# First-segment hidden activations staged in SBUF, their low half computed on GpSimd, and most weight low halves moved to VectorE

A Trainium2 kernel in raw Bass, reviewed for correctness before it was run.

## The reference

~~~python
import numpy as np
import jax
import jax.numpy as jnp
def _softmax(x, axis=-1):
    return jax.nn.softmax(x, axis=axis)
def _gelu(x):
    return jax.nn.gelu(x, approximate=True)
def _silu(x):
    return jax.nn.silu(x)
def _sigmoid(x):
    return jax.nn.sigmoid(x)
def _layernorm(x, axis=-1, eps=1e-05):
    m = jnp.mean(x, axis=axis, keepdims=True)
    v = jnp.var(x, axis=axis, keepdims=True)
    return (x - m) / jnp.sqrt(v + eps)
def _scatter_add(tgt, idx, src, axis=0):
    return tgt.at[idx].add(src)
def _segment_sum(src, seg, n):
    return jax.ops.segment_sum(src, seg, n)
kernel_name = 'mk_macaron_d1_jaxref_r8_c6a4de'
def setup_inputs(seed: int=0):
    np.random.seed(seed)
    _w = jnp.asarray
    def _L0_attn_setup():
        import jax, jax.numpy as jnp
        import numpy as np
        EPS = 1e-05
        NUM_HEADS = 16
        def _linear_attention(x, Wq, Wk, Wv, Wo, bo):
            B, L, E = x.shape
            H = NUM_HEADS
            D = E // H
            q = (x @ Wq.T).reshape(B, L, H, D)
            k = (x @ Wk.T).reshape(B, L, H, D)
            v = (x @ Wv.T).reshape(B, L, H, D)
            phi_q = jax.nn.elu(q) + 1.0
            phi_k = jax.nn.elu(k) + 1.0
            pq = jnp.moveaxis(phi_q, 1, 0)
            pk = jnp.moveaxis(phi_k, 1, 0)
            vt = jnp.moveaxis(v, 1, 0)
            S0 = jnp.zeros((B, H, D, D), x.dtype)
            z0 = jnp.zeros((B, H, D), x.dtype)
            def step(carry, inp):
                S, z = carry
                pq_t, pk_t, v_t = inp
                S = S + pk_t[..., :, None] * v_t[..., None, :]
                z = z + pk_t
                num = jnp.einsum('bhd,bhde->bhe', pq_t, S)
                den = jnp.sum(pq_t * z, axis=-1, keepdims=True) + EPS
                return ((S, z), num / den)
            (_, _), out = jax.lax.scan(step, (S0, z0), (pq, pk, vt))
            out = jnp.moveaxis(out, 0, 1).reshape(B, L, E)
            return out @ Wo.T + bo
        key = jax.random.key(seed)
        ks = jax.random.split(key, 6)
        B, L, E = (4, 512, 128)
        s = 1.0 / np.sqrt(E)
        return {'x': jax.random.normal(ks[0], (B, L, E), jnp.float32), 'Wq': jax.random.normal(ks[1], (E, E), jnp.float32) * s, 'Wk': jax.random.normal(ks[2], (E, E), jnp.float32) * s, 'Wv': jax.random.normal(ks[3], (E, E), jnp.float32) * s, 'Wo': jax.random.normal(ks[4], (E, E), jnp.float32) * s, 'bo': jnp.zeros((E,), jnp.float32)}
    _L0_attn_in = _L0_attn_setup()
    def _L0_ffn_setup():
        import jax, jax.numpy as jnp
        import numpy as np
        NUM_EXPERTS = 8
        HIDDEN = 128
        FFN = 512
        BATCH = 2
        SEQ = 256
        key = jax.random.key(seed)
        k_x, k_g, k_u, k_d = jax.random.split(key, 4)
        scale_in = 1.0 / np.sqrt(HIDDEN)
        scale_mid = 1.0 / np.sqrt(FFN)
        return {'hidden_states': jax.random.normal(k_x, (BATCH, SEQ, HIDDEN), dtype=jnp.float32), 'Wg': jax.random.normal(k_g, (NUM_EXPERTS, HIDDEN, FFN), dtype=jnp.float32) * scale_in, 'Wu': jax.random.normal(k_u, (NUM_EXPERTS, HIDDEN, FFN), dtype=jnp.float32) * scale_in, 'Wd': jax.random.normal(k_d, (NUM_EXPERTS, FFN, HIDDEN), dtype=jnp.float32) * scale_mid}
    _L0_ffn_in = _L0_ffn_setup()
    _d = {'L0_attn_x': _L0_attn_in['x'], 'L0_attn_Wq': _L0_attn_in['Wq'], 'L0_attn_Wk': _L0_attn_in['Wk'], 'L0_attn_Wv': _L0_attn_in['Wv'], 'L0_attn_Wo': _L0_attn_in['Wo'], 'L0_attn_bo': _L0_attn_in['bo'], 'L0_ffn_Wg': _L0_ffn_in['Wg'], 'L0_ffn_Wu': _L0_ffn_in['Wu'], 'L0_ffn_Wd': _L0_ffn_in['Wd']}
    _x0 = _d['L0_attn_x']
    _d['L0_attn_x'] = jax.random.normal(jax.random.fold_in(jax.random.key(seed), 1), (8, 1024, 128), dtype=_x0.dtype)
    del _x0
    return _d
def reference(L0_attn_x, L0_attn_Wq, L0_attn_Wk, L0_attn_Wv, L0_attn_Wo, L0_attn_bo, L0_ffn_Wg, L0_ffn_Wu, L0_ffn_Wd):
    def _L0_attn_ref(x, Wq, Wk, Wv, Wo, bo):
        import jax, jax.numpy as jnp
        import numpy as np
        EPS = 1e-05
        NUM_HEADS = 16
        def _linear_attention(x, Wq, Wk, Wv, Wo, bo):
            B, L, E = x.shape
            H = NUM_HEADS
            D = E // H
            q = (x @ Wq.T).reshape(B, L, H, D)
            k = (x @ Wk.T).reshape(B, L, H, D)
            v = (x @ Wv.T).reshape(B, L, H, D)
            phi_q = jax.nn.elu(q) + 1.0
            phi_k = jax.nn.elu(k) + 1.0
            pq = jnp.moveaxis(phi_q, 1, 0)
            pk = jnp.moveaxis(phi_k, 1, 0)
            vt = jnp.moveaxis(v, 1, 0)
            S0 = jnp.zeros((B, H, D, D), x.dtype)
            z0 = jnp.zeros((B, H, D), x.dtype)
            def step(carry, inp):
                S, z = carry
                pq_t, pk_t, v_t = inp
                S = S + pk_t[..., :, None] * v_t[..., None, :]
                z = z + pk_t
                num = jnp.einsum('bhd,bhde->bhe', pq_t, S)
                den = jnp.sum(pq_t * z, axis=-1, keepdims=True) + EPS
                return ((S, z), num / den)
            (_, _), out = jax.lax.scan(step, (S0, z0), (pq, pk, vt))
            out = jnp.moveaxis(out, 0, 1).reshape(B, L, E)
            return out @ Wo.T + bo
        return _linear_attention(x, Wq, Wk, Wv, Wo, bo)
    def _L0_ffn_ref(hidden_states, Wg, Wu, Wd):
        import jax, jax.numpy as jnp
        import numpy as np
        NUM_EXPERTS = 8
        HIDDEN = 128
        FFN = 512
        BATCH = 2
        SEQ = 256
        B, S, H = hidden_states.shape
        x = hidden_states.reshape(-1, H)
        def expert_step(acc, w):
            wg, wu, wd = w
            h = jax.nn.silu(x @ wg) * (x @ wu)
            return (acc + h @ wd, None)
        acc, _ = jax.lax.scan(expert_step, jnp.zeros_like(x), (Wg, Wu, Wd))
        return acc.reshape(B, S, H)
    x = L0_attn_x
    x = x + 0.5 * _L0_ffn_ref(_layernorm(x, axis=-1), L0_ffn_Wg, L0_ffn_Wu, L0_ffn_Wd)
    x = x + _L0_attn_ref(_layernorm(x, axis=-1), L0_attn_Wq, L0_attn_Wk, L0_attn_Wv, L0_attn_Wo, L0_attn_bo)
    x = x + 0.5 * _L0_ffn_ref(_layernorm(x, axis=-1), L0_ffn_Wg, L0_ffn_Wu, L0_ffn_Wd)
    return x
_drawn_inputs = setup_inputs
def setup_inputs(seed=0):
    import zlib
    import numpy as np
    out = dict(_drawn_inputs(seed))
    spreads = {'L0_attn_bo': (0.0, 0.1)}
    factors = {'L0_attn_Wq': 4.188}
    for name, (base, spread) in spreads.items():
        noise = np.random.default_rng([zlib.crc32(name.encode()), seed]).standard_normal(out[name].shape)
        drawn = base * np.exp(spread * noise) if base else spread * noise
        out[name] = jnp.asarray(drawn.astype(out[name].dtype))
    for name, factor in factors.items():
        out[name] = (out[name] * factor).astype(out[name].dtype)
    return out
~~~

## The kernel before

This version passed the check below.

Parts that the change does not touch are left out, as marked.

~~~python
from collections import defaultdict
from contextlib import ExitStack
import concourse.bass as bass
from concourse import mybir
P = 128
F32 = mybir.dt.float32
F16 = mybir.dt.float16
I32 = mybir.dt.int32
ALU = mybir.AluOpType
ACT = mybir.ActivationFunctionType
AX = mybir.AxisListType
LN_EPS = 1e-5
ATT_EPS = 1e-5
HEADS = 16
W_EXP = 4
MIN_EXP = 40
H_EXP = 2 * (7 + W_EXP + 1) - 15
EXP_MASK = 0x7F800000
LAG = 4
PACE = 10
ATT_STEP = 102
NORM_LEAD = 18
SPARE = 680
def macaron_program(nc, x_d, wq_d, wk_d, wv_d, wo_d, bo_d, wg_d, wu_d, wd_d, out_d):
    B, L, E = x_d.shape
    X, _, FF = wg_d.shape
    D = E // HEADS
    T = 512
    TT = T // P
    BB = L // T
    NB = B * BB
    SL = FF // P
    NC = X * SL
    NP = 4
    NU_A = NC // NP
    assert E == P and BB == 2 and FF % P == 0 and L % T == 0 and X % NP == 0
    MAXIMA = [(0, "w_scale", 1), (0, "w_max", (0, 2)), (1, "w_max", (0, 3)), (2, "w_max", (1, 1)), (3, "w_max", (1, 2)),
              (4, "w_max", (1, 3)), (4, "w_diag", 2), (5, "w_scale", 2),
              (8, "w_max", (2, 1)), (9, "w_max", (2, 2)), (10, "w_max", (2, 3)), (10, "w_diag", 3), (11, "w_scale", 3),
              (14, "h_scales", 0)]
    WARM = (22, 4, 9)
    AHEAD = 11
    SPREADS = [(0, 1), (7, 2), (13, 3)]
    LATE = {("d", 0): 1, ("g", 2): 6, ("u", 2): 7, ("d", 2): 11}
    VECTOR_LOW = {("d", 0): 2, ("g", 2): 7, ("u", 2): 7}
    order = [(1, 0), (1, 1), (1, 2), (1, 3), (2, 0), (1, 4), (2, 1), (1, 5), (2, 2), (1, 6), (1, 7)]
    order += [(2, b) for b in range(3, B)]
    segs = [(f, b * BB + j) for f, b in order for j in range(BB)]
    seg_of = {fb: s for s, fb in enumerate(segs)}
    NS = len(segs)
    NU = NS * NC
    assert B == 8 and len(seg_of) == 2 * NB
    pe_at, act_at, dve_at, pool_at, sp_at = (defaultdict(list) for _ in range(5))
    load, pair, held = defaultdict(int), {}, {}
    def room(t, n):
        share = {t: min(n, SPARE - load[t])}
        if share[t] < min(n, 192):
            return None
        while sum(share.values()) < n:
            t += 1
            share[t] = min(n - sum(share.values()), SPARE)
            if load[t] + share[t] > SPARE:
                return None
        return share
    def vector(t, kind, i, n, two=False):
        while True:
            share = room(t, n)
            if share and not (two and any(pair.get(u) == "pool" for u in share)):
                break
            t += 1
        for u, part in share.items():
            load[u] += part
            if two:
                pair[u] = "dve"
        dve_at[t].append((kind, i))
        end = max(share)
        return end + (SPARE - load[end] < 192)
    def gpsimd(t, kind, i, units):
        while any(t + k in pair for k in range(units)):
            t += 1
        pair.update({t + k: "pool" for k in range(units)})
        pool_at[t].append((kind, i))
        return t + units
    def take(t, kind, i, then=None):
        while t in held or t + 1 in held or (then and room(t + 1, T + 64) is None):
            t += 1
        held[t] = held[t + 1] = (kind, i)
        pe_at[t].append((kind, i))
        if then:
            vector(t + 1, then, i, T + 64)
        return t
    normed = {"": 0, "att_": 0}
    def layer_norm(t, i, of):
        t = vector(t, of + "stats", i, SPARE)
        t = vector(t, of + "aggr", i, SPARE // 2)
        pool_at[t].append((of + "rstd", i))
        t = vector(t + 2, of + "shift", i, 64)
        t = max(t, normed[of])
        for j in range(TT):
            act_at[t + j].append((of + "norm", TT * i + j))
        act_at[t + TT].append((of + "hi", i))
        t = vector(t + TT + 1, of + "lo", i, T + 64)
        sp_at[t].append((of + "T", i))
        normed[of] = t
        return t + 1
    for x in range(X):
        for w, lead in (("g", -4), ("u", -3), ("d", 1)):
            t = LATE.get((w, x), SL * x + lead)
            if x or w == "d":
                act_at[t].append(("w" + w + "_hi", x))
                if (w, x) in VECTOR_LOW:
                    dve_at[VECTOR_LOW[w, x]].append(("w" + w + "_lo", x))
                    load[VECTOR_LOW[w, x]] += SPARE
                else:
                    pool_at[t].append(("w" + w + "_lo", x))
    for t, kind, i in MAXIMA:
        dve_at[t].append((kind, i))
        load[t] += SPARE
    for t, i in SPREADS:
        held[t - 1] = held[t] = ("spread", i)
        pe_at[t].append(("spread", i))
    def blocks_of(b):
        return range(b * BB, (b + 1) * BB)
    for s, (f, blk) in enumerate(segs):
        if s:
            layer_norm(NC * s - NORM_LEAD, s, "")
        if s == 0:
            take(NU_A + LAG + 1, "out_T", 0, "resid")
        t = take(NC * (s + 1) + LAG + 1, "out_T", s + 1, "resid")
        if f == 2:
            sp_at[t + 2].append(("out", s + 1))
    t = NC // 2
    for i, w in enumerate("qkvo"):
        t = take(t + 2, "watt_T", i)
# ... lines 135 to 140 left out
    def att_head(b, at):
        for j, a in enumerate(blocks_of(b)):
            t = layer_norm(max(at + 8 * j, NC * (seg_of[1, a] + 1) + LAG + 4), a, "att_")
            gpsimd(t, "x_bias", a, 1)
            t = take(t + 3, "proj_k", a)
# ... lines 146 to 150 left out
        t += 2
        while (t - LAG + 4) % NC < 8 or any(load[t + k] or act_at[t + k] for k in range(1, 4)):
            t += 1
        act_at[t].append(("exp", b))
        load.update({t + k: SPARE for k in range(1, 4)})
        exp_at.append(t)
        t += 4
# ... lines 158 to 164 left out
        for a in blocks_of(b):
            t = vector(t, "z_scan", a, 2 * T + 64, True)
            z = gpsimd(t, "q_z", a, 1)
        return begin, z
    def att_rounds(b, stored, t, before, rounds):
        begin = v = max(stored + 2, rounds)
# ... lines 171 to 193 left out
        for a in blocks_of(b):
            t = take(t + 1, "wo", a, "att_resid")
        assert t + 2 <= NC * seg_of[2, b * BB] - NORM_LEAD
        return t, u
    exp_at, heads, ends = [], [], (0, 0)
    for b in range(B + 1):
        if b < B:
            heads.append(att_head(b, NC + LAG + 4 + ATT_STEP * b))
        if b:
            ends = att_rounds(b - 1, *heads[b - 1], *ends)
    FIRST, LAST = -1, NU + LAG + 8
    down_in = defaultdict(list)
    later = {}
    for n in range(NU):
        later[n + LAG] = n + LAG + (n % NC == 0 or n == NU_A)
    for t in exp_at:
        later.update({t - 3: t + 1, t - 2: t + 1, t - 1: t + 2, t: t + 2})
    for n in range(NU):
        down_in[max(later[n + LAG], max(down_in, default=0))].append(n)
    consumer = {"norm_T": "lo", "out_T": "resid", "proj_k": "k_evac", "proj_q": "q_evac",
# ... lines 214 to 218 left out
    with ExitStack() as ctx:
        def sb(name, shape, dt=F32):
            return ctx.enter_context(nc.sbuf_tensor(name, shape, dt))
        wg_hi, wg_lo = sb("wg_hi", [P, NC * P], F16), sb("wg_lo", [P, NC * P], F16)
        wu_hi, wu_lo = sb("wu_hi", [P, NC * P], F16), sb("wu_lo", [P, NC * P], F16)
        wd_hi, wd_lo = sb("wd_hi", [P, NC * P], F16), sb("wd_lo", [P, NC * P], F16)
        x_tok = sb("x_tok", [P, NB * TT, E])
        n_raw = NC * P
        NR = 3
        names = [("k_act", L), ("k_lin", L), ("q_act", L), ("q_lin", L), ("v_T", 2 * L), ("rden", L), ("num", L),
                 ("k_rep", NR * L), ("q_rep", NR * L), ("kv", NR * L)]
        arena = sb("arena", [P, max(3 * n_raw, sum(n for _, n in names))])
        raw_g, raw_u, raw_d = (arena[:, i * n_raw:(i + 1) * n_raw] for i in range(3))
        part, at = {}, 0
        for name, n in names:
            part[name] = arena[:, at:at + n]
            at += n
        ka, kl, qa, ql = part["k_act"], part["k_lin"], part["q_act"], part["q_lin"]
        v_T, rden, num = part["v_T"], part["rden"], part["num"]
        def ring(name, i):
            return part[name][:, i % NR * L:(i % NR + 1) * L]
        silu_sb = sb("silu_sb", [P, 3, T])
        NH = 8
        h_hi, h_lo = sb("h_hi", [P, NH, T], F16), sb("h_lo", [P, NH, T], F16)
        down_sb = sb("down_sb", [P, T])
        NX = 2
        xn, xa = sb("xn", [P, NX, 2, T], F16), sb("xa", [P, BB, 2, T], F16)
        xn_hi, xn_lo, xa_hi, xa_lo = xn[:, :, 0, :], xn[:, :, 1, :], xa[:, :, 0, :], xa[:, :, 1, :]
        xn_tok = sb("xn_tok", [P, 2, T])
        half_tok = sb("half_tok", [P, 4, 2, T], F16)
        stats = sb("stats", [P, 4, TT, 6])
        mean_var = sb("mean_var", [P, 4, TT, 2])
        var_eps, rstd = sb("var_eps", [P, 4, TT]), sb("rstd", [P, 4, TT])
        shift = sb("shift", [P, 4, TT])
        minus_half = sb("minus_half", [P, TT])
        ident, ones = sb("ident", [P, P]), sb("ones", [P, P])
        max_diag = sb("max_diag", [P, 2, P])
        watt_raw = [sb(f"w{w}_raw", [P, P]) for w in "qkvo"]
        watt_t = [sb(f"w{w}_T", [P, P]) for w in "qkvo"]
        watt_hi = [sb(f"w{w}_hi", [P, P], F16) for w in "qkv"]
# ... lines 259 to 264 left out
        def col(i):
            return scal[:, i:i + 1]
        def cells(j, k, m=1):
            return scal[:, 9 * j + k:9 * j + k + m]
        amax_row, amax_all, pow2, scale, unscale = ([cells(j, k) for k in range(9)] for j in range(5))
        G, U, DN, Q, K, V = (0, 2), (1, 3), (4, 5), 6, 7, 8
        h_first, h_scale, gu_unscale = [col(45), col(46)], [col(47), col(48)], [col(49), col(50)]
        out_scale, out_rec = [col(51), col(52), col(53)], col(54)
        def group(n):
            return int(n % NC >= NU_A)
        raw_of = (raw_g, raw_u, raw_d)
        def piece(w, i):
            return raw_of[w][:, i * n_raw // NP:(i + 1) * n_raw // NP]
        psum = [ctx.enter_context(nc.psum_tensor(f"bank{i}", [P, T], F32)) for i in range(8)]
        NG, NUP = 3, 3
        gate_ps, up_ps, down_ps, misc_ps = psum[0:3], psum[3:6], psum[6], psum[7]
        rep_d = nc.dram_tensor("rep_scratch", (B, 2, P, L), F32, kind="Internal").ap()
        term_d = nc.dram_tensor("term_scratch", (B, D, P, P), F32, kind="Internal").ap()
        rden_d = nc.dram_tensor("rden_scratch", (B, HEADS, L), F32, kind="Internal").ap()
        sems = {}
        def sem(name):
            if name not in sems:
                sems[name] = ctx.enter_context(nc.semaphore(name))
            return sems[name]
        x_rows = x_d.rearrange("b l e -> (b l) e")
        out_rows = out_d.rearrange("b l e -> (b l) e")
        def block_rows(rows, blk):
            return rows[blk * T:(blk + 1) * T, :].rearrange("(t p) e -> p t e", p=P)
        def x_block(blk):
            return x_tok[:, blk * TT:(blk + 1) * TT, :]
        def x_flat(blk):
            return x_block(blk).rearrange("p t e -> p (t e)")
        def cols(j, n=T):
            return slice(j * n, (j + 1) * n)
        def by_vector(w, x):
            return x == 0 and w != "d" or (w, x) in VECTOR_LOW
        def low_of(w, x):
            return sem(f"w{w}_lo" if by_vector(w, x) else f"w{w}_lo_pool")
        def low_count(w, x):
            return sum(by_vector(w, y) == by_vector(w, x) for y in range(x + 1))
        SPREAD = [(0, 2), (4, 1), (2, 2), (5, 1)]
        def added(r):
            return BB * (r // D * (D - 1) + r % D)
        block = ctx.enter_context(nc.Block())
        @block.sync
        def _(sp):
# ... lines 311 to 332 left out
            for n in range(FIRST, LAST):
                for kind, i in sp_at[n]:
                    if kind == "T":
                        sp.wait_ge(sem("lo"), i + 1)
                        if i >= NX:
                            sp.wait_ge(sem("up"), NC * (i - NX + 1))
                        sp.dma_start_transpose(xn[:, i % NX, :, :].rearrange("p h (t q) -> p (h t) q", q=P),
                                               half_tok[:, i % 2, :, :].rearrange("p h n -> p (h n)")
# ... lines 341 to 391 left out
        def _(pe):
# ... lines 393 to 408 left out
            def gate(n):
                s, c = divmod(n, NC)
                i, bank = s % NX, gate_ps[n % NG]
                if n == 0:
                    pe.wait_ge(sem("lo"), 1)
                elif c == 0:
                    pe.wait_ge(sem(f"xn_T{i}"), 16 * ((s - 1) // NX + 1 if i else s // NX))
                if s == 0 and c % SL == 0:
                    pe.wait_ge(low_of("g", c // SL), low_count("g", c // SL))
                if n >= NG:
                    pe.wait_ge(sem("silu"), n - NG + 1)
                pe.matmul(bank[:, :], wg_hi[:, cols(c, P)], xn_hi[:, i, :], start=True, stop=False)
                pe.matmul(bank[:, :], wg_hi[:, cols(c, P)], xn_lo[:, i, :], start=False, stop=False)
                pe.matmul(bank[:, :], wg_lo[:, cols(c, P)], xn_hi[:, i, :], start=False, stop=True).then_inc(sem("gate"), 1)
            def up(n):
                s, c = divmod(n, NC)
                i, bank = s % NX, up_ps[n % NUP]
                if s == 0 and c % SL == 0:
                    pe.wait_ge(low_of("u", c // SL), low_count("u", c // SL))
                if n >= NUP:
                    pe.wait_ge(sem("h_lo"), n - NUP + 1)
                pe.matmul(bank[:, :], wu_hi[:, cols(c, P)], xn_hi[:, i, :], start=True, stop=False)
                pe.matmul(bank[:, :], wu_hi[:, cols(c, P)], xn_lo[:, i, :], start=False, stop=False)
                pe.matmul(bank[:, :], wu_lo[:, cols(c, P)], xn_hi[:, i, :], start=False, stop=True).then_inc(sem("up"), 1)
            def down(n):
                s, c = divmod(n, NC)
                i = n % NH
                pe.wait_ge(sem("h_lo"), n + 1)
                if s == 0 and c % SL == 0:
                    pe.wait_ge(low_of("d", c // SL), low_count("d", c // SL))
                if n == NU_A or c == 0 and s:
                    pe.wait_ge(sem("down_evac"), s + 1)
                first, last = c == 0 or n == NU_A, c == NC - 1 or n == NU_A - 1
                pe.matmul(down_ps[:, :], wd_lo[:, cols(c, P)], h_hi[:, i, :], start=first, stop=False)
                pe.matmul(down_ps[:, :], wd_hi[:, cols(c, P)], h_hi[:, i, :], start=False, stop=False)
                pe.matmul(down_ps[:, :], wd_hi[:, cols(c, P)], h_lo[:, i, :], start=False, stop=last
                          ).then_inc(sem("down"), 1)
            def project(w, j):
                pe.matmul(misc_ps[:, :], watt_hi[w][:, :], xa_hi[:, j, :], start=True, stop=False)
                pe.matmul(misc_ps[:, :], watt_hi[w][:, :], xa_lo[:, j, :], start=False, stop=False)
                return pe.matmul(misc_ps[:, :], watt_lo[w][:, :], xa_hi[:, j, :], start=False, stop=True)
            def idle(k):
                for _ in range(k):
                    pe.matmul(gate_ps[0][:, 0:P], ones[:, :], ones[:, :], start=True, stop=True)
            pe.wait_ge(sem("pool_half"), 1)
            idle(WARM[0])
# ... lines 455 to 461 left out
            for n in range(FIRST, LAST):
                for kind, i in pe_at[n]:
                    if kind == "spread":
                        spread(i)
                if NG <= n < NU:
                    gate(n)
                if 0 <= n < NU:
                    up(n)
                for i in down_in[n]:
                    down(i)
                for kind, i in pe_at[n]:
                    if kind == "out_T":
# ... lines 474 to 509 left out
        def _(act):
            def norm(blk, t, k, out):
                act.activation(xn_tok[:, k // 2, cols(t, P)], x_tok[:, blk * TT + t, :], ACT.Identity,
                               bias=shift[:, k, t:t + 1], scale=rstd[:, k, t:t + 1]).then_inc(sem(out), 1)
            def weight_high(w, hi, raw, of, x):
                late = int(x >= X // NP)
                act.wait_ge(sem("w_scale"), (1, 3)[late] if w != "d" else (2, 4)[late])
                act.activation(hi[:, cols(x, FF)], raw[:, cols(x, FF)], ACT.Copy, scale=scale[of[late]]
                               ).then_inc(sem(f"w{w}_hi"), 1)
            def silu(n):
                act.wait_ge(sem("gate"), n + 1)
                if n >= 3:
                    act.wait_ge(sem("h"), n - 2)
                act.activation(silu_sb[:, n % 3, :], gate_ps[n % NG][:, :], ACT.Silu, scale=unscale[G[group(n)]]
                               ).then_inc(sem("silu"), 1)
            def high(n):
                act.wait_ge(sem("h"), n + 1)
                if n >= NH:
                    act.wait_ge(sem("down"), n - NH + 1)
                act.activation(h_hi[:, n % NH, :], up_ps[n % NUP][:, :], ACT.Copy).then_inc(sem("h_hi"), 1)
            def down_evac(e):
                act.wait_ge(sem("down"), NC * e if e else NU_A)
                if e:
                    act.wait_ge(sem("out_T"), e)
                act.wait_ge(sem("out_scale"), min(e + 1, 3))
                act.activation(down_sb[:, :], down_ps[:, :], ACT.Copy, scale=out_scale[min(e, 2)]).then_inc(sem("down_evac"), 1)
            act.wait_ge(sem("pool_half"), 1)
            act.activation(warm[:, :], minus_half[:, :], ACT.Silu)
            act.wait_ge(sem("shift"), 1)
            for t in range(TT):
                norm(0, t, 0, "norm")
            act.wait_ge(sem("norm_T"), 1)
            act.activation(xn_hi[:, 0, :], misc_ps[:, :], ACT.Copy).then_inc(sem("hi"), 1)
            weight_high("g", wg_hi, raw_g, G, 0)
            weight_high("u", wu_hi, raw_u, U, 0)
            for n in range(FIRST, LAST):
                if n >= NC + LAG and (n - LAG) % NC == 0:
                    down_evac((n - LAG) // NC)
                elif n == NU_A + LAG:
                    down_evac(0)
                if 0 <= n < NU:
                    silu(n)
                if 0 <= n - 1 < NU:
                    high(n - 1)
                for kind, i in act_at[n]:
# ... lines 555 to 566 left out
                    elif kind == "hi":
                        act.wait_ge(sem("norm"), TT * (i + 1))
                        if i >= 3:
                            act.wait_ge(sem(f"xn_T{i % NX}"), 16 * ((i - 3) // NX + 1 if i % NX else (i - 2) // NX))
                        act.activation(half_tok[:, i % 2, 0, :], xn_tok[:, 0, :], ACT.Copy).then_inc(sem("hi"), 1)
                    elif kind == "att_norm":
                        a, t = divmod(i, TT)
# ... lines 574 to 578 left out
                    elif kind == "att_hi":
                        act.wait_ge(sem("att_norm"), TT * (i + 1))
                        if i >= BB:
                            act.wait_ge(sem(f"xa_T{i % BB}"), 16 * (i // BB))
                        act.activation(half_tok[:, 2 + i % 2, 0, :], xn_tok[:, 1, :], ACT.Copy).then_inc(sem("att_hi"), 1)
                    elif kind == "k_evac":
                        b, j = divmod(i, BB)
                        act.wait_ge(sem("proj_k"), i + 1)
                        if b:
                            act.wait_ge(sem("store_k"), 16 * b)
                            act.wait_ge(sem("z_scan"), BB * b)
                            act.wait_ge(sem("q_z"), BB * b)
                        act.activation(ka[:, cols(j)], misc_ps[:, :], ACT.Copy, scale=unscale[K])
                        act.activation(kl[:, cols(j)], misc_ps[:, :], ACT.Relu, scale=unscale[K]).then_inc(sem("k_evac"), 1)
                    elif kind == "q_evac":
# ... lines 594 to 612 left out
                    elif kind == "watt_copy":
                        act.wait_ge(sem("watt_T"), i + 1)
                        act.activation(watt_t[i][:, :], misc_ps[:, 0:P], ACT.Copy).then_inc(sem("watt_copy"), 1)
                    elif kind == "watt_hi":
                        act.wait_ge(sem("watt_scale"), i + 1)
# ... lines 618 to 620 left out
        def _(dve):
# ... lines 622 to 640 left out
            def diagonal(i):
                k, m = SPREAD[i]
                dve.wait_ge(sem("w_max"), (2, 3, 9, 12)[i])
                if i > 1:
                    parts = amax_part[:, 0:2, :] if m == 2 else amax_part[:, 2:3, :]
                    dve.tensor_reduce(cells(0, k, m), parts, AX.X, ALU.max).then_inc(sem("w_row"), 1)
                    dve.wait_ge(sem("w_row"), i - 1)
# ... lines 648 to 669 left out
            def group_scales(z):
                dve.wait_ge(sem("w_scale"), 1 + 2 * z)
                dve.tensor_scalar(h_first[z], scale[G[z]], 2.0 ** -H_EXP, None, ALU.mult)
                dve.tensor_scalar(gu_unscale[z], unscale[G[z]], unscale[U[z]], 0.5 * 2.0 ** H_EXP, ALU.mult, ALU.mult
                                  ).then_inc(sem("h_first"), 1)
            def group_out(z):
                dve.wait_ge(sem("w_scale"), 2 + 2 * z)
                dve.wait_ge(sem("h_first"), z + 1)
                dve.tensor_tensor(out_scale[z], gu_unscale[z], unscale[DN[z]], ALU.mult).then_inc(sem("out_scale"), 1)
            def weight_low(w, hi, lo, raw, of, x):
                dve.wait_ge(sem(f"w{w}_hi"), x + 1)
                dve.scalar_tensor_tensor(lo[:, cols(x, FF)], raw[:, cols(x, FF)], scale[of[x >= X // NP]], hi[:, cols(x, FF)],
                                         ALU.mult, ALU.subtract).then_inc(low_of(w, x), 1)
            def h(n):
                dve.wait_ge(sem("silu"), n + 1)
                dve.wait_ge(sem("up"), n + 1)
                if n == 0 or n == NU_A:
                    dve.wait_ge(sem("h_first"), group(n) + 1)
                elif n == NC:
                    dve.wait_ge(sem("h_scales"), 1)
                dve.scalar_tensor_tensor(up_ps[n % NUP][:, :], silu_sb[:, n % 3, :], (h_scale if n >= NC else h_first)[group(n)],
                                         up_ps[n % NUP][:, :],
                                         ALU.mult, ALU.mult).then_inc(sem("h"), 1)
            def low(n):
                dve.wait_ge(sem("h_hi"), n + 1)
                dve.tensor_tensor(h_lo[:, n % NH, :], up_ps[n % NUP][:, :], h_hi[:, n % NH, :], ALU.subtract
                                  ).then_inc(sem("h_lo"), 1)
            chain = {"scale": 0, "mean_var": 0}
            dve.wait_ge(sem("x_in0"), 16)
            norm_stats(0, 0, "stats")
            norm_aggr(0, "stats", 1, "var_eps")
            norm_shift(0, "rstd", 1, "shift")
            for w in range(2):
                piece_max(w, 0, amax_row[w])
            dve.wait_ge(sem("pool_const"), 1)
            diagonal(0)
            dve.wait_ge(sem("hi"), 1)
            dve.tensor_tensor(xn_lo[:, 0, :], misc_ps[:, :], xn_hi[:, 0, :], ALU.subtract).then_inc(sem("lo"), 1)
            weight_scale(0)
            group_scales(0)
# ... lines 710 to 714 left out
            for n in range(FIRST, LAST):
                if 0 <= n < NU:
                    h(n)
                for kind, i in dve_at[n]:
# ... lines 719 to 729 left out
                    elif kind == "w_scale":
                        weight_scale(i)
                        if i == 2:
                            group_scales(1)
                        else:
                            group_out(i // 2)
                    elif kind == "h_scales":
# ... lines 737 to 741 left out
                        for z in range(2):
                            made = dve.tensor_scalar(h_scale[z], out_scale[z], out_rec, h_first[z], ALU.mult, ALU.mult)
                        made.then_inc(sem("h_scales"), 1)
                    elif kind == "stats":
                        f, blk = segs[i]
                        if f == 1:
                            dve.wait_ge(sem(f"x_in{blk}"), 16)
                        else:
                            dve.wait_ge(sem("att_resid"), blk + 1)
                        norm_stats(blk, i % 2, "stats")
# ... lines 752 to 755 left out
                    elif kind == "lo":
                        dve.wait_ge(sem("hi"), i + 1)
                        dve.tensor_tensor(half_tok[:, i % 2, 1, :], xn_tok[:, 0, :], half_tok[:, i % 2, 0, :], ALU.subtract
                                          ).then_inc(sem("lo"), 1)
                    elif kind == "resid":
# ... lines 761 to 771 left out
                    elif kind == "att_lo":
                        dve.wait_ge(sem("att_hi"), i + 1)
                        dve.tensor_tensor(half_tok[:, 2 + i % 2, 1, :], xn_tok[:, 1, :], half_tok[:, 2 + i % 2, 0, :],
                                          ALU.subtract).then_inc(sem("att_lo"), 1)
                    elif kind == "phi_k":
                        dve.wait_ge(sem("exp_k"), i // BB + 1)
# ... lines 778 to 785 left out
                    elif kind == "z_scan":
                        j = i % BB
                        dve.wait_ge(sem("phi_k"), i + 1)
                        if j:
                            dve.wait_ge(sem("z_scan"), i)
                        first = kl[:, j * T - 1:j * T] if j else 0.0
                        dve.tensor_tensor_scan(kl[:, cols(j)], ka[:, cols(j)], ka[:, cols(j)], first, ALU.add, ALU.bypass
                                               ).then_inc(sem("z_scan"), 1)
                    elif kind == "kv_scan":
# ... lines 795 to 797 left out
                        if j:
                            dve.wait_ge(sem("kv_scan"), i)
                        first = buf[:, j * T - 1:j * T] if j else 0.0
                        dve.tensor_tensor_scan(buf[:, cols(j)], buf[:, cols(j)], buf[:, cols(j)], first, ALU.add, ALU.bypass
                                               ).then_inc(sem("kv_scan"), 1)
                    elif kind == "q_state":
# ... lines 804 to 810 left out
                        state = ring("kv", r)[:, cols(j)]
                        dve.tensor_tensor(state if d else num[:, cols(j)], ring("q_rep", r)[:, cols(j)], state, ALU.mult
                                          ).then_inc(sem("q_state"), 1)
                    elif kind == "den":
# ... lines 815 to 834 left out
                    elif kind == "watt_max":
                        dve.wait_ge(sem("watt_copy"), i + 1)
                        dve.tensor_reduce(amax_row[Q + i], watt_t[i][:, :], AX.X, ALU.max, apply_absolute_value=True
                                          ).then_inc(sem("watt_row"), 1)
                        dve.wait_ge(sem("watt_row"), i + 1)
                        if i:
                            dve.wait_ge(sem("watt_spread"), i)
                        else:
                            dve.wait_ge(sem("spread"), 4)
                        dve.tensor_scalar(max_diag[:, 0, :], ident[:, :], amax_row[Q + i], None, ALU.mult
                                          ).then_inc(sem("watt_diag"), 1)
                    elif kind == "watt_scale":
                        dve.wait_ge(sem("watt_spread"), i + 1)
                        take_scale(Q + i, 1, "watt_scale")
                    elif kind == "watt_lo":
                        dve.wait_ge(sem("watt_hi"), i + 1)
                        dve.scalar_tensor_tensor(watt_lo[i][:, :], watt_t[i][:, :], scale[Q + i], watt_hi[i][:, :],
                                                 ALU.mult, ALU.subtract).then_inc(sem("watt_lo"), 1)
                if 0 <= n <= AHEAD:
                    low(n)
                elif AHEAD < n - 1 < NU:
                    low(n - 1)
        @block.gpsimd
        def _(pool):
            def row_pow(k, done, value, out):
                pool.wait_ge(sem(done), value)
                pool.tensor_tensor(rstd[:, k, :], var_eps[:, k, :], minus_half[:, :], ALU.pow).then_inc(sem(out), 1)
            def weight_low(w, hi, lo, raw, of, x):
                pool.wait_ge(sem(f"w{w}_hi"), x + 1)
                scaled = raw[:, cols(x, FF)]
                pool.tensor_scalar(scaled, scaled, scale[of[x >= X // NP]], None, ALU.mult).then_inc(sem("w_scaled"), 1)
                chain["scaled"] += 1
                pool.wait_ge(sem("w_scaled"), chain["scaled"])
                pool.tensor_tensor(lo[:, cols(x, FF)], scaled, hi[:, cols(x, FF)], ALU.subtract).then_inc(low_of(w, x), 1)
            chain = {"scaled": 0}
            pool.memset(ident[:, :], 0.0).then_inc(sem("pool_zero"), 1)
            pool.memset(ones[:, :], 1.0)
            pool.memset(minus_half[:, :], -0.5).then_inc(sem("pool_half"), 1)
            pool.wait_ge(sem("pool_zero"), 1)
            pool.affine_select(out=ident[:, :], in_=ident[:, :], compare_op=ALU.not_equal, fill=1.0,
                               base=0, pattern=[[-1, P]], channel_multiplier=1).then_inc(sem("pool_const"), 1)
            pool.wait_ge(sem("pool_half"), 1)
            row_pow(0, "var_eps", 1, "rstd")
            for n in range(FIRST, LAST):
                for kind, i in pool_at[n]:
                    if kind == "wg_lo":
                        weight_low("g", wg_hi, wg_lo, raw_g, G, i)
                    elif kind == "wu_lo":
                        weight_low("u", wu_hi, wu_lo, raw_u, U, i)
                    elif kind == "wd_lo":
                        weight_low("d", wd_hi, wd_lo, raw_d, DN, i)
                    elif kind == "rstd":
                        row_pow(i % 2, "var_eps", i + 1, "rstd")
                    elif kind == "att_rstd":
                        row_pow(2 + i % 2, "att_var_eps", i + 1, "att_rstd")
                    elif kind == "x_bias":
                        if i == 0:
                            pool.wait_ge(sem("bo_in"), 16)
                        pool.wait_ge(sem("att_norm"), TT * (i + 1))
                        bias = bo_all[:, :].rearrange("p (a e) -> p a e", a=1).to_broadcast([P, TT, E])
                        pool.tensor_tensor(x_block(i), x_block(i), bias, ALU.add).then_inc(sem("x_bias"), 1)
                    elif kind == "q_z":
                        j = i % BB
                        pool.wait_ge(sem("z_scan"), i + 1)
                        pool.wait_ge(sem("phi_q"), i + 1)
                        pool.tensor_tensor(ql[:, cols(j)], qa[:, cols(j)], kl[:, cols(j)], ALU.mult).then_inc(sem("q_z"), 1)
                    elif kind == "k_v":
                        b, d = divmod(i, D)
                        pool.wait_ge(sem(f"k_rep{i % NR}"), 16 * (i // NR + 1))
                        pool.wait_ge(sem("v_evac"), BB * (b + 1))
                        if i >= NR:
                            pool.wait_ge(sem("q_state"), BB * (i - NR + 1))
                            if (i - NR) % D:
                                pool.wait_ge(sem("num_add"), added(i - NR))
                        for j in range(BB):
                            pool.tensor_tensor(ring("kv", i)[:, cols(j)], ring("k_rep", i)[:, cols(j)],
                                               v_T[:, cols(b % 2 * BB + j)],
                                               ALU.mult).then_inc(sem("k_v"), 1)
                    elif kind == "num_add":
                        if i % D > 1:
                            pool.wait_ge(sem("num_add"), added(i - 1))
                        for j in range(BB):
                            pool.wait_ge(sem("q_state"), BB * i + j + 1)
                            pool.tensor_tensor(num[:, cols(j)], num[:, cols(j)], ring("kv", i)[:, cols(j)], ALU.add
                                               ).then_inc(sem("num_add"), 1)
_INS = ['L0_attn_x', 'L0_attn_Wq', 'L0_attn_Wk', 'L0_attn_Wv', 'L0_attn_Wo', 'L0_attn_bo',
        'L0_ffn_Wg', 'L0_ffn_Wu', 'L0_ffn_Wd']
def kernel(**inputs):
# ... lines 923 to 928 left out
    for name in _INS:
        a = _np.ascontiguousarray(inputs[name])
        arrays[f"in_{name}"] = a
        args.append(nc.dram_tensor(f"in_{name}", a.shape, _mybir.dt.from_np(a.dtype), kind="ExternalInput").ap())
    shape = inputs['L0_attn_x'].shape
    out = nc.dram_tensor("out_0", shape, _mybir.dt.float32, kind="ExternalOutput").ap()
    macaron_program(nc, *args, out)
    r = _run(nc, [arrays], core_ids=[0])
    return r.results[0]["out_0"]
~~~

## The change

During the first segment (units 0 to 31) the product `h` now goes to a four-slot SBUF ring in the unused tail of the arena instead of back into the `up` PSUM bank. The bank is therefore free as soon as VectorE has read it, and GpSimd, which cannot read PSUM, can compute the fp16 low half of `h` under a new semaphore `h_lo_first`. In exchange VectorE takes the low halves of nearly all expert weights through a larger `VECTOR_LOW` table. The planner's `load` for those trips is lowered by `T + 64` to account for the work that left VectorE.

~~~diff
--- before.py
+++ after.py
@@ -38,12 +38,11 @@
               (4, "w_max", (1, 3)), (4, "w_diag", 2), (5, "w_scale", 2),
               (8, "w_max", (2, 1)), (9, "w_max", (2, 2)), (10, "w_max", (2, 3)), (10, "w_diag", 3), (11, "w_scale", 3),
               (14, "h_scales", 0)]
     WARM = (22, 4, 9)
-    AHEAD = 11
     SPREADS = [(0, 1), (7, 2), (13, 3)]
     LATE = {("d", 0): 1, ("g", 2): 6, ("u", 2): 7, ("d", 2): 11}
-    VECTOR_LOW = {("d", 0): 2, ("g", 2): 7, ("u", 2): 7}
+    VECTOR_LOW = {("d", 0): 2, ("g", 2): 7, ("u", 2): 7, **{(w, x): SL * x - 2 + 5 * (w == "d") for w in "gud" for x in range(2 + (w != "d"), X)}}
     order = [(1, 0), (1, 1), (1, 2), (1, 3), (2, 0), (1, 4), (2, 1), (1, 5), (2, 2), (1, 6), (1, 7)]
     order += [(2, b) for b in range(3, B)]
     segs = [(f, b * BB + j) for f, b in order for j in range(BB)]
     seg_of = {fb: s for s, fb in enumerate(segs)}
@@ -102,8 +101,9 @@
         t = vector(t + TT + 1, of + "lo", i, T + 64)
         sp_at[t].append((of + "T", i))
         normed[of] = t
         return t + 1
+    load.update({t: -(T + 64) for t in range(NC)})
     for x in range(X):
         for w, lead in (("g", -4), ("u", -3), ("d", 1)):
             t = LATE.get((w, x), SL * x + lead)
             if x or w == "d":
@@ -236,8 +236,11 @@
         ka, kl, qa, ql = part["k_act"], part["k_lin"], part["q_act"], part["q_lin"]
         v_T, rden, num = part["v_T"], part["rden"], part["num"]
         def ring(name, i):
             return part[name][:, i % NR * L:(i % NR + 1) * L]
+        NHF = 4
+        def h_sb(n):
+            return arena[:, 3 * n_raw + n % NHF * T:3 * n_raw + (n % NHF + 1) * T]
         silu_sb = sb("silu_sb", [P, 3, T])
         NH = 8
         h_hi, h_lo = sb("h_hi", [P, NH, T], F16), sb("h_lo", [P, NH, T], F16)
         down_sb = sb("down_sb", [P, T])
@@ -424,17 +427,19 @@
                 s, c = divmod(n, NC)
                 i, bank = s % NX, up_ps[n % NUP]
                 if s == 0 and c % SL == 0:
                     pe.wait_ge(low_of("u", c // SL), low_count("u", c // SL))
-                if n >= NUP:
-                    pe.wait_ge(sem("h_lo"), n - NUP + 1)
+                if n >= NC + NUP:
+                    pe.wait_ge(sem("h_lo"), n - NUP - NC + 1)
+                elif n >= NUP:
+                    pe.wait_ge(sem("h"), n - NUP + 1)
                 pe.matmul(bank[:, :], wu_hi[:, cols(c, P)], xn_hi[:, i, :], start=True, stop=False)
                 pe.matmul(bank[:, :], wu_hi[:, cols(c, P)], xn_lo[:, i, :], start=False, stop=False)
                 pe.matmul(bank[:, :], wu_lo[:, cols(c, P)], xn_hi[:, i, :], start=False, stop=True).then_inc(sem("up"), 1)
             def down(n):
                 s, c = divmod(n, NC)
                 i = n % NH
-                pe.wait_ge(sem("h_lo"), n + 1)
+                pe.wait_ge(sem("h_lo"), n - NC + 1) if n >= NC else pe.wait_ge(sem("h_lo_first"), n + 1)
                 if s == 0 and c % SL == 0:
                     pe.wait_ge(low_of("d", c // SL), low_count("d", c // SL))
                 if n == NU_A or c == 0 and s:
                     pe.wait_ge(sem("down_evac"), s + 1)
@@ -525,9 +530,9 @@
             def high(n):
                 act.wait_ge(sem("h"), n + 1)
                 if n >= NH:
                     act.wait_ge(sem("down"), n - NH + 1)
-                act.activation(h_hi[:, n % NH, :], up_ps[n % NUP][:, :], ACT.Copy).then_inc(sem("h_hi"), 1)
+                act.activation(h_hi[:, n % NH, :], up_ps[n % NUP][:, :] if n >= NC else h_sb(n), ACT.Copy).then_inc(sem("h_hi"), 1)
             def down_evac(e):
                 act.wait_ge(sem("down"), NC * e if e else NU_A)
                 if e:
                     act.wait_ge(sem("out_T"), e)
@@ -686,9 +691,11 @@
                 if n == 0 or n == NU_A:
                     dve.wait_ge(sem("h_first"), group(n) + 1)
                 elif n == NC:
                     dve.wait_ge(sem("h_scales"), 1)
-                dve.scalar_tensor_tensor(up_ps[n % NUP][:, :], silu_sb[:, n % 3, :], (h_scale if n >= NC else h_first)[group(n)],
+                if NHF <= n < NC:
+                    dve.wait_ge(sem("h_lo_first"), n - NHF + 1)
+                dve.scalar_tensor_tensor(up_ps[n % NUP][:, :] if n >= NC else h_sb(n), silu_sb[:, n % 3, :], (h_scale if n >= NC else h_first)[group(n)],
                                          up_ps[n % NUP][:, :],
                                          ALU.mult, ALU.mult).then_inc(sem("h"), 1)
             def low(n):
                 dve.wait_ge(sem("h_hi"), n + 1)
@@ -849,11 +856,9 @@
                     elif kind == "watt_lo":
                         dve.wait_ge(sem("watt_hi"), i + 1)
                         dve.scalar_tensor_tensor(watt_lo[i][:, :], watt_t[i][:, :], scale[Q + i], watt_hi[i][:, :],
                                                  ALU.mult, ALU.subtract).then_inc(sem("watt_lo"), 1)
-                if 0 <= n <= AHEAD:
-                    low(n)
-                elif AHEAD < n - 1 < NU:
+                if NC <= n - 1 < NU:
                     low(n - 1)
         @block.gpsimd
         def _(pool):
             def row_pow(k, done, value, out):
@@ -865,8 +870,13 @@
                 pool.tensor_scalar(scaled, scaled, scale[of[x >= X // NP]], None, ALU.mult).then_inc(sem("w_scaled"), 1)
                 chain["scaled"] += 1
                 pool.wait_ge(sem("w_scaled"), chain["scaled"])
                 pool.tensor_tensor(lo[:, cols(x, FF)], scaled, hi[:, cols(x, FF)], ALU.subtract).then_inc(low_of(w, x), 1)
+            def low(n):
+                pool.wait_ge(sem("h_hi"), n + 1)
+                if n >= NH:
+                    pool.wait_ge(sem("down"), n - NH + 1)
+                pool.tensor_tensor(h_lo[:, n % NH, :], h_sb(n), h_hi[:, n % NH, :], ALU.subtract).then_inc(sem("h_lo_first"), 1)
             chain = {"scaled": 0}
             pool.memset(ident[:, :], 0.0).then_inc(sem("pool_zero"), 1)
             pool.memset(ones[:, :], 1.0)
             pool.memset(minus_half[:, :], -0.5).then_inc(sem("pool_half"), 1)
@@ -875,8 +885,10 @@
                                base=0, pattern=[[-1, P]], channel_multiplier=1).then_inc(sem("pool_const"), 1)
             pool.wait_ge(sem("pool_half"), 1)
             row_pow(0, "var_eps", 1, "rstd")
             for n in range(FIRST, LAST):
+                if 0 <= n - 1 < NC:
+                    low(n - 1)
                 for kind, i in pool_at[n]:
                     if kind == "wg_lo":
                         weight_low("g", wg_hi, wg_lo, raw_g, G, i)
                     elif kind == "wu_lo":
~~~

## The check

The check is the build for the chip, then a run in the instruction-level simulator with its race detector on. The run must end, and the outputs must be finite and agree with the reference within bounds. The ways it can end:

A. it passes
B. a data race: two accesses to the same memory (SBUF, PSUM or DRAM) that nothing orders, a PSUM bank conflict among them
C. a semaphore race: a wait that different increments can meet, or an increment or clear that is not ordered with a wait and can change what the wait sees
D. deadlock or hang: instructions wait on each other for ever, whether the build finds the cycle, the simulator stops, or the run times out
E. NaN or inf turns up in an output or on the way
F. wrong values: finite, but they differ from the reference by more than the check allows
G. a read of memory that was never written or still holds another tile's data, or an access out of bounds
H. the build refuses the kernel: no space, an operand or instruction that the hardware rules do not allow, or a check of the builder such as low-precision accumulation
I. the chip stops the program with an error

## The review, before the run

The constants are NC = 32, SL = 4, NU_A = 8, LAG = 4, NH = 8, NHF = 4 and n_raw = 4096.

**Arena overlap.** `h_sb` covers columns 12288 to 14335 of a 17408-column arena. The raw weights end at 12288, so the ring is in bounds. It shares bytes with `q_rep` slots 1 and 2. The first attention traffic comes after `down(31)`, which waits for `h_lo_first` 32. From there the chain runs through `down_evac`, `out_T`, `resid`, the attention norm and the projections. That orders every ring access before any `q_rep` load.

**Ring reuse.** `h(n)` waits for `h_lo_first >= n - 3`, which is `low(n-4)` on GpSimd. That `low` itself waited for `h_hi >= n - 3`, so both readers of the slot are finished. Safe.

**`up` banks.** For 3 <= n < 35, `up(n)` waits for `h >= n - 2`. Only `h(n-3)` touches that bank in the first segment, because `high` reads `h_sb`. From n = 35 the wait is `h_lo >= n - 34`, which is exactly VectorE's `low(n-3)` counted from unit 32. Safe.

**`h_lo` slots and `down`.** `down(n)` waits for `h_lo_first >= n + 1` below 32 and for `h_lo >= n - 31` above. At the handover, `high(32)` waits for `down >= 25`, so slot 0 is free before VectorE writes it. Safe.

**Weight semaphores.** Only g1, u1 and d1 remain on GpSimd. `low_of` and `low_count` split the counts per engine, and each engine increments in order of x. Safe.

**Planner.** Negative `load` directly changes only the room in trips below 32. Stats for segment 1 still find room around trips 15 and 16. No assertion looks threatened.

**Order inside a VectorE trip.** This deserves the least trust. The new entries are g and u for x = 3..7 at trips 10, 14, 18, 22, 26, and d for x = 2..7 at `SL * x - 2 + 5`, which is 11, 15, ..., 31. Their producers on ScalarE are as follows:
- g2 and u2 high halves run at trips 6 and 7 and need `w_scale` 3, which VectorE makes in trip 5. VectorE consumes them in trip 7. Safe.
- g3 and u3 high halves run at trips 8 and 9 and are consumed in trip 10. Safe.
- d2: `LATE` puts `wd_hi` 2 at ScalarE trip 11. With `late = int(x >= X // NP)` equal to 1, it waits for `w_scale` at `(2, 4)[late]`, which is 4.

The fourth `w_scale` increment comes from `weight_scale(3)`, scheduled by `(11, "w_scale", 3)`, also in VectorE trip 11. The loop over x that runs `dve_at[VECTOR_LOW[w, x]].append(...)` precedes the loop `for t, kind, i in MAXIMA`. So `dve_at[11]` begins `("wd_lo", 2), ("w_scale", 3)`, and `for kind, i in dve_at[n]` runs them in that order.

VectorE therefore first runs `weight_low` for d2, which executes `dve.wait_ge(sem("wd_hi"), x + 1)` with value 3. The third `wd_hi` is ScalarE's, held at `w_scale >= 4`. That increment sits behind VectorE's own wait, so neither engine can move.

No other path breaks the cycle. Counts 1 to 3 of `w_scale` come from the scales of indices 0, 1 and 2, which agrees with `group_scales` waiting for `1 + 2 * z` and `group_out` for `2 + 2 * z`. `scale[5]`, which d2 needs, does not exist before `weight_scale(3)`. TensorE reaches trip 13, issues `spread(3)`, and then stops in `down(8)`, which needs the d2 low half. GpSimd then waits for `h_hi`.

In the old version GpSimd did the d2 low half, so VectorE went straight to `w_scale` 3 in trip 11.

**Numerics.** `h` stays fp32 in SBUF as it was in PSUM, and the subtraction is the same. No concern.

Before trip 11 no unordered access was found that would be reported first.

Chances: A 3%, B 2%, C 1%, D 91%, E 0.5%, F 1%, G 0.5%, H 1%, I 0%.

Forecast: D

## The result

The version deadlocked.

~~~text
DeadlockException: Deadlock detected!
simulate(): machine quiescent with 11 timeline(s) still parked — deadlock:
  core 0 I-13842: parked on SemWait { wait: SyncWait { sync_type: semaphore, id: 170, ant_name: Some("w_scale"), wait_mode: sem_ge_imm, wait_value: Some(4), wait_reg: None }, receive_overhead_ns: 8 }
  core 0 I-13844: parked on DeviceAcquire { device: Engine { engine: Activation, component: WAIT_STAGE }, role: OTHER, parts: DeviceParts { mask: 65535, mode: 0 } }
  core 0 I-20903: parked on SemWait { wait: SyncWait { sync_type: semaphore, id: 201, ant_name: Some("wd_hi"), wait_mode: sem_ge_imm, wait_value: Some(3), wait_reg: None }, receive_overhead_ns: 7 }
  core 0 I-20905: parked on DeviceAcquire { device: Engine { engine: DVE, component: WAIT_STAGE }, role: OTHER, parts: DeviceParts { mask: 65535, mode: 0 } }
  core 0 I-20907: parked on DeviceAcquire { device: Engine { engine: DVE, component: WAIT_STAGE }, role: OTHER, parts: DeviceParts { mask: 65535, mode: 0 } }
  core 0 I-20909: parked on DeviceAcquire { device: Engine { engine: DVE, component: WAIT_STAGE }, role: OTHER, parts: DeviceParts { mask: 65535, mode: 0 } }
  core 0 I-20911: parked on DeviceAcquire { device: Engine { engine: DVE, component: WAIT_STAGE }, role: OTHER, parts: DeviceParts { mask: 65535, mode: 0 } }
  core 0 I-20913: parked on DeviceAcquire { device: Engine { engine: DVE, component: WAIT_STAGE }, role: OTHER, parts: DeviceParts { mask: 65535, mode: 0 } }
  core 0 I-27811: parked on SemWait { wait: SyncWait { sync_type: semaphore, id: 200, ant_name: Some("h_hi"), wait_mode: sem_ge_imm, wait_value: Some(12), wait_reg: None }, receive_overhead_ns: 8 }
  core 0 I-86: parked on SemWait { wait: SyncWait { sync_type: semaphore, id: 133, ant_name: Some("lo"), wait_mode: sem_ge_imm, wait_value: Some(2), wait_reg: None }, receive_overhead_ns: 0 }
  core 0 I-946: parked on SemWait { wait: SyncWait { sync_type: semaphore, id: 177, ant_name: Some("wd_lo"), wait_mode: sem_ge_imm, wait_value: Some(2), wait_reg: None }, receive_overhead_ns: 12 }
  Core 0: DVE waits for ACT, ACT waits for DVE.
  Core 0: DVE is stuck at I-20903 (TensorScalarPtr, kernel.py:686): wd_hi (Sem201) is 2 and must be >= 3. ACT I-13842 (Activation, kernel.py:522) would add 1, but ACT is stuck at it; 5 more instructions would add to it.
  Core 0: ACT is stuck at I-13842 (Activation, kernel.py:522): w_scale (Sem170) is 3 and must be >= 4. DVE I-20911 (Reciprocal, kernel.py:671) would add 1, but comes 4 instructions after I-20903, where DVE is stuck.
[cut]
~~~

## The repair

A later version passed the same check. Against the failing version:

~~~diff
--- before.py
+++ after.py
@@ -34,20 +34,20 @@
     NP = 4
     NU_A = NC // NP
     assert E == P and BB == 2 and FF % P == 0 and L % T == 0 and X % NP == 0
     MAXIMA = [(0, "w_scale", 1), (0, "w_max", (0, 2)), (1, "w_max", (0, 3)), (2, "w_max", (1, 1)), (3, "w_max", (1, 2)),
               (4, "w_max", (1, 3)), (4, "w_diag", 2), (5, "w_scale", 2),
               (8, "w_max", (2, 1)), (9, "w_max", (2, 2)), (10, "w_max", (2, 3)), (10, "w_diag", 3), (11, "w_scale", 3),
               (14, "h_scales", 0)]
     WARM = (22, 4, 9)
     SPREADS = [(0, 1), (7, 2), (13, 3)]
-    LATE = {("d", 0): 1, ("g", 2): 6, ("u", 2): 7, ("d", 2): 11}
-    VECTOR_LOW = {("d", 0): 2, ("g", 2): 7, ("u", 2): 7, **{(w, x): SL * x - 2 + 5 * (w == "d") for w in "gud" for x in range(2 + (w != "d"), X)}}
+    LATE = {("d", 0): 1, ("g", 2): 6, ("u", 2): 7, ("d", 2): 12}
+    VECTOR_LOW = {("d", 0): 2, ("g", 2): 7, ("u", 2): 7, **{(w, x): SL * x - 2 + 5 * (w == "d") for w in "gud" for x in range(3, X)}, ("d", 2): 12}
     order = [(1, 0), (1, 1), (1, 2), (1, 3), (2, 0), (1, 4), (2, 1), (1, 5), (2, 2), (1, 6), (1, 7)]
     order += [(2, b) for b in range(3, B)]
     segs = [(f, b * BB + j) for f, b in order for j in range(BB)]
     seg_of = {fb: s for s, fb in enumerate(segs)}
     NS = len(segs)
     NU = NS * NC
     assert B == 8 and len(seg_of) == 2 * NB
     pe_at, act_at, dve_at, pool_at, sp_at = (defaultdict(list) for _ in range(5))
     load, pair, held = defaultdict(int), {}, {}
~~~

## Why

The fault is a circular wait between VectorE and ScalarE. It comes from the new `VECTOR_LOW` entry for d2 meeting the unchanged `LATE` and `MAXIMA` entries in the same trip.

**Where each piece lands**
- With `SL` = 4, `SL * x - 2 + 5 * (w == "d")` gives trip 11 for d at x = 2.
- `LATE` has `("d", 2): 11`, so ScalarE makes the d2 high half in trip 11.
- `MAXIMA` has `(11, "w_scale", 3)`, so VectorE makes the last expert-weight scale in trip 11 as well.

**Code order on VectorE, trip 11.** The loop over x appends to `dve_at` before the `MAXIMA` loop does, and the trip runs its list in append order.
1. `h(11)`.
2. `weight_low` for d2, which begins with `dve.wait_ge(sem(f"w{w}_hi"), x + 1)`, that is `wd_hi >= 3`.
3. `weight_scale(3)`, whose increment takes `w_scale` from 3 to 4.

**Code order on ScalarE, trip 11.**
1. `silu(11)` and `high(10)`.
2. `weight_high` for d2. Here `late` is 1, so it waits for `w_scale >= 4`, and only then does its activation take `wd_hi` from 2 to 3.

VectorE's wait at its step 2 can be met only by ScalarE's activation. That activation can start only after VectorE's step 3, which stands behind step 2 in the same queue. The tool reports this cycle: `wd_hi (Sem201) is 2 and must be >= 3` and `w_scale (Sem170) is 3 and must be >= 4`. It adds that the missing increment `comes 4 instructions after I-20903, where DVE is stuck`.

**The other parked engines are consequences**
- `wd_lo` at 2 is the wait in `down(8)`: d0 and d2 are the first two d low halves on VectorE. `later` places `down(8)` in trip 13.
- `h_hi` at 12 is GpSimd's `low(11)`. ScalarE would make the twelfth increment in its trip 12.
- `lo` at 2 fits the transpose for segment 1.

In the passing version, GpSimd did the d2 low half. VectorE had no wait for the d2 high half ahead of the scale (its only earlier wait on `wd_hi` was for d0, in trip 2), so the scale could be made.

**The repair.** The new entry `("d", 2): 12` in `VECTOR_LOW` removes the fault. VectorE now makes `w_scale` reach 4 in trip 11 and waits for the d2 high half in trip 12. This cures the order; no wait was dropped or weakened.

Changing the range to `range(3, X)` leaves g and u as they were and drops the computed d2 entry. The later key would have overridden that entry anyway.

Moving `LATE` for d2 from 11 to 12 does not look necessary to break the cycle. With ScalarE left at 11 and VectorE at 12, the scale still comes before VectorE's wait. That combination was not run. The move lets `silu(12)` and `high(11)` go ahead of the wait for the scale.

The two moves were tested only together. The rest of the change (the SBUF ring, `h_lo_first`, the GpSimd `low`, the negative `load`) is untouched by the repair and passed with it.

## On a chip

Yes, the chip would hang too: ScalarE and VectorE take their instructions in strict order, and the missing increment is queued behind the wait that needs it. This rests on the code, on the Trainium skill's page "PSUM — Partial Sum Buffer", which says that the ScalarE and VectorE queues are strict FIFO, and on its page "Debugging Trainium Hangs", which lists an unsatisfiable set of semaphore waits as a cause of hangs and gives `NRT_TIMEOUT` or status 1204 as the way such an execute ends; no chip run is shown.

## The review in hindsight

The review was right about the letter, the pair of engines and the two semaphore values.

The deciding step was to stop treating "trip 11" as one moment and ask for the order inside it. It noted that the loop filling `VECTOR_LOW` entries precedes the `MAXIMA` loop. From that it wrote that `dve_at[11]` begins `("wd_lo", 2), ("w_scale", 3)`, and set this against `(2, 4)[late]` on ScalarE. It also checked g2/u2, whose scale it found made in trip 5, and g3/u3, whose high halves it found made in trips 8 and 9, before it came to d2. It did not write out the later entries one by one.

Its account of the engines that stall afterwards also matches the report: TensorE in `down(8)` on the d2 low half, and GpSimd on `h_hi`.

The places it called safe (arena overlap, ring reuse, `up` banks, `h_lo` slots) stayed as they were in the version that later passed.

## What to carry to other kernels

When work moves from one engine's queue to another, list every wait it brings along and every increment that sits behind it in the receiving queue, those of the same trip included. Then follow each wait back through the increments it cannot be met without. If one of them is later in the same in-order queue, the kernel hangs, even when the trip numbers of producer and consumer are equal. In a table-driven schedule like VectorE's here, the table entries of a trip run in the order in which they were appended, so read the fill loops and not only the trip numbers.
